# A change to a kernel

A Trainium2 kernel in raw Bass. Each change is traced through the code before it is run; then its result is given, and at the end why.

## The inputs

From the reference program:

~~~python
kernel_name = 'mk_flamingo_gated_d1_seqx_r4_3ddd8d'
~~~

The reference program's inputs, by name, type and shape:

~~~text
x: float32 [4, 512, 512]
ctx_2048: float32 [4, 1601, 512]
g_xattn: float32 [1]
g_ffn: float32 [1]
L0_ffn_w_gate: float32 [1408, 512]
L0_ffn_w_up: float32 [1408, 512]
L0_ffn_w_down: float32 [512, 1408]
L0_ffn_up_reorder_index: int32 [512]
L0_ffn_down_reorder_index: int32 [1408]
~~~

## The kernel

This version passes the check below. Parts that the changes do not touch are left out, as marked.

~~~python
import concourse.bass as bass
from concourse import mybir
from contextlib import ExitStack
def flamingo_gated_block(nc, x_d, ctx_d, gx_d, gf_d, wg_d, wu_d, wd_d, didx_d, out_d):
    nc.disable_value_cache = True
    f32, f16, bf16, i32 = mybir.dt.float32, mybir.dt.float16, mybir.dt.bfloat16, mybir.dt.int32
    ALU = mybir.AluOpType
    ACT = mybir.ActivationFunctionType
    AX = mybir.AxisListType
    B, S, D = x_d.shape
    SK = ctx_d.shape[1]
    I = wg_d.shape[0]
    P = 128
    H = 16
    HD = D // H
    SCALE = HD ** -0.5
    MASKED = -10000.0
    QT = S // P
    NG, GH = 4, 4
    GALL = B * NG
    NEAR = SK - S
    NT = (SK + P - 1) // P
    KT = [(P * t, min(P, SK - P * t)) for t in range(NT)]
    Q0 = [max(0, P * t - NEAR) for t in range(NT)]
    DT = NEAR // P
    BAND = P - NEAR % P
    VW = HD + 1
    ST = 3 * HD + 1
    IT = I // P
    DC = D // P
    GC = 4
    CW = I // GC
    FP8_MAX = 448.0
    EXP_BITS = 0x7F800000
    MIN_EXP, ROUND = 2.0 ** -6, 1.5 * 2.0 ** 20
    MIN_SIZE, SIZE_ROUND = 2.0 ** -6 * (1.0 + 2.0 ** -16), 2.0 ** 20 - 1.0
    MIN_ROUND = 16384.234375
    NEG = -1.0e30
    EPS = 1e-5
    NP = 6
    LAG = 2
    NR = 4
    NJ = 2 * IT + DC
    PAIRS = GH // 2
    STEPS = PAIRS * NT
    SPB = NG * STEPS
    HALVES = ((0, P // 2), (P // 2, P))
# ... lines 48 to 57 left out
    CH = len(chunks)
    assert CH == STEPS
    AHEAD = 6
    def max_job_at(at):
        gg, j = divmod(at + AHEAD, STEPS)
        return (gg + 1, j) if gg + 1 < GALL else None
    STAGE_AT, SUMS_AT, SUF_AT, FINISH_AT, MT_AT = {6: 1, 10: 2, 12: 3, 13: 4, 19: 0}, 6, 8, STEPS - AHEAD, 23
    NORM_AT, X_STATS_AT, OUT_STATS_AT = (8, 9, 14, 16), (12, 13, 14, 15), (6, 7, 8, 9)
    PARTS = (1, 2, 3, 4, 0)
    LAST = GALL * STEPS
    ROWS_AT, UP_AT, HIDDEN_AT, DOWN_AT = 5, (7, 9, 11, 13), 23, 25
    HC = (IT + 1) // 2
    H_COLS = (slice(0, HC * P), slice(HC * P, I))
    TILES = B * QT
    TAIL = TILES - QT
    TILE_STEPS, TILE_PERIOD = 27, 22
    END = LAST + 8
    def tile_base(n):
        return STEPS * (n + NG) + 15 if n < TAIL - 3 else LAST - 1 - TILE_PERIOD * (TAIL - n)
    def with_mask(n):
        return n == TAIL - 1
    def sized(n):
        return n + 1 if n < TAIL - 1 else n
    def tiles_at(at):
        now = [(n, at - tile_base(n)) for n in range(TAIL) if 0 <= at - tile_base(n) < TILE_STEPS]
        if at == LAST + 7:
            return [(TAIL - 1, DOWN_AT)]
        return [(n, k) for n, k in now if (n, k) != (TAIL - 1, DOWN_AT)]
    PERIOD, NORM_ROWS, ROW_STATS, SCALE_ROWS, ROUND_ROWS, TURN_ROWS, KEEP_ROWS = 20, 0, 17, 58, 61, 43, 89
    UP, GATE, BEND, GATE_UP, HIDDEN = (49, 62, 62, 68), (102, 105, 107, 112), (102, 112, 113, 117), (72, 84, 84, 84), (106, 113, 114, 123)
    HIDDEN_STATS, SCALE_HIDDEN, ROUND_HIDDEN, TURN_HIDDEN, KEEP_HIDDEN = 124, (127, 138), (127, 142), 96, 144
    DOWN, OUT, ADD_OUT, LAST_OUT = 109, 165, 143, 218
    TAIL_END = 219 + PERIOD * (QT - 1)
    def tail_at(at):
        return [(n, at - PERIOD * (n - TAIL)) for n in range(TAIL, TILES)]
    def before_in_set(n):
        return n - 1 if n < TAIL else n - 2
    def weight_base(j):
        return 1 + 7 * j if j < DC else 1 + 7 * DC + 19 * (j - DC) // 5
    def weight_turn_at(j):
        return weight_base(j) + (8 if j < DC else 4)
    def turned_at(at):
        pp, rest = divmod(at - 4, NT)
        return pp - 1 if rest == 0 and 1 <= pp <= GALL * PAIRS else None
    banks, before_in_bank, latest, dve_count, act_count = {}, {}, {}, {}, {}
    spare, last_in, before_values, slots = {}, {}, {}, []
    def fits_one_bank(job):
        return job[0] in ("turn", "suf", "shift", "rows", "down", "stage") or job[0] == "weight" and job[1] >= DC
    def spare_bank(at):
        pp = min((at - LAG) // NT, GALL * PAIRS - 1)
        rest = (at - LAG) % NT
        if at < LAG + 1 or rest in (0, NT - 1) and at < LAST + LAG:
            return None
        return 2 + (pp + 1) % 2
    FIRST_BANKS = {1: None, 2: None, 3: 1, 4: 0, 0: 2}
    def numbered(*job, at=None, alone=None):
        one = spare_bank(at) if at is not None and fits_one_bank(job) else alone
        if one is not None and one in last_in:
            last_at, last_job = last_in[one]
            if at - last_at < 2 and "weight" in (job[0], last_job[0]):
                one = None
        if alone is not None:
            banks[job] = one
        elif one is not None:
            last_in[one] = (at, job)
            banks[job], spare[job] = one, min((at - LAG) // NT, GALL * PAIRS - 1)
        elif job[0] in ("rows", "up", "hidden", "down") and job[1] >= TAIL:
            banks[job] = 2 * (sum(1 for other in banks if other[0] in ("rows", "up", "hidden", "down") and other[1] >= TAIL) % 4)
        else:
            banks[job] = 4 + 2 * (len(slots) % 2)
            slots.append(job)
        before_in_bank[job] = latest.get(banks[job])
        latest[banks[job]] = job
        if job[0] not in ("weight", "shift", "rows", "hidden") and not (job[0] == "up" and job[1] >= TAIL):
            dve_count[job] = len(dve_count) + 1
        if job[0] in ("weight", "shift", "rows", "hidden") or job[0] == "up" and job[1] < TILES - QT:
            act_count[job] = len(act_count) + 1
    for part in PARTS:
        numbered("stage", 0, part, alone=FIRST_BANKS[part])
# ... lines 137 to 143 left out
    for at in range(END):
        gg, u = divmod(at, STEPS)
        if LAG <= at < LAST + LAG and (at - LAG) % NT == 0:
            before_values[(at - LAG) // NT] = latest.get(2 + (at - LAG) // NT % 2)
        if max_job_at(at) is not None:
            numbered("max", *max_job_at(at), at=at)
        if gg + 2 < GALL and u in STAGE_AT:
            numbered("stage", gg + 2, STAGE_AT[u], at=at)
        if turned_at(at) is not None:
            numbered("turn", turned_at(at), at=at)
        if gg < GALL and u == SUF_AT:
# ... lines 155 to 157 left out
        for n, k in tiles_at(at):
            if k == ROWS_AT:
                numbered("rows", n, at=at)
            if k in UP_AT:
                numbered("up", n, UP_AT.index(k), at=at)
            if k == HIDDEN_AT:
                numbered("hidden", n, at=at)
            if k == DOWN_AT:
                numbered("down", n, at=at)
        for j in range(NJ):
# ... lines 168 to 171 left out
    for at in range(TAIL_END):
        for n, k in tail_at(at):
            if k == TURN_ROWS:
                numbered("rows", n)
            for c in range(GC):
                if k == UP[c]:
                    numbered("up", n, c)
            if k == TURN_HIDDEN:
                numbered("hidden", n)
            if k == DOWN:
                numbered("down", n)
    with ExitStack() as ctx:
        def sb(name, shape, dt=f32):
            return ctx.enter_context(nc.sbuf_tensor(name, shape, dt))
        def sem(name):
            return ctx.enter_context(nc.semaphore(name))
# ... lines 188 to 232 left out
        den = sb("den", [P, 2, QT, 2])
        scs = sb("scs", [P, QT, 8])
        wsc = sb("wsc", [P, 2, 3])
        hmax = sb("hmax", [P, GC])
        warm = sb("warm", [P, QT])
        ff = sb("ff", [P, 4 * I])
        t_q0, t_T0 = sb("t_q0", [P, I], bf16), sb("t_T0", [P, I], bf16)
        diag = sb("diag", [P, P])
        t_g = (ff[:, 0:I], kstf[0][:, 0:I])
        t_u = (ff[:, I:2 * I], kstf[0][:, I:2 * I])
        t_v = (ff[:, 2 * I:3 * I], kstf[1][:, 0:I])
        t_m = (ff[:, 3 * I:4 * I], kstf[1][:, I:2 * I])
        t_q = (t_q0[:, :], pr[:, 0:2, :].rearrange("p a n -> p (a n)").bitcast(bf16)[:, 0:I])
        t_T = (t_T0[:, :], pr[:, 2:4, :].rearrange("p a n -> p (a n)").bitcast(bf16)[:, 0:I])
        def tile_set(n):
            return 1 if n >= TAIL and n % 2 == 0 else 0
        vfl = vf[:, :, :, :].rearrange("p t h d -> p (t h d)")
        def rows_of(n):
            if n >= TAIL:
                at = 3 * D * (n - TAIL)
                v, m = vfl[:, at:at + D], vfl[:, at + D:at + 2 * D]
                q, T = (vfl[:, at + 2 * D + D // 2 * i:at + 2 * D + D // 2 * (i + 1)].bitcast(bf16) for i in range(2))
                return v, v, m, q, T.rearrange("p (c n) -> p c n", c=DC)
            e = tile_set(n)
            return (t_v[e][:, 0:D], t_v[e][:, D:2 * D], t_m[e][:, 0:D], t_q[e][:, 0:D],
                    t_T[e][:, 0:D].rearrange("p (c n) -> p c n", c=DC))
        def out_rows(n):
            return t_g[0][:, 0:D] if n < TAIL else rows_of(n)[2]
        def weight_job(j):
            if j < DC:
                return (t_g[0], t_u[0])[j % 2], (t_m[0], t_v[0])[j % 2], (t_q[0], t_T[0])[j % 2]
            i, half_of = (j - DC) % NR // 2, slice((j - DC) % 2 * D, (j - DC) % 2 * D + D)
            return (t_g[0], t_u[0])[i][:, half_of], (t_m[0], t_v[0])[i][:, half_of], (t_q[0], t_T[0])[j % 2][:, 0:D]
        ps = ctx.enter_context(nc.psum_tensor("ps", [P, 8, 512], f32))
        def bank16(n, dt):
            return ps[:, n, :].bitcast(dt)
        def bank(job):
            return banks[job]
        def slot(job):
            return ps[:, bank(job):bank(job) + (1 if job in spare else 2), :].rearrange("p a b -> p (a b)")
        consts, gin, idx_in = sem("consts"), sem("gin"), sem("idx_in")
        gate_mm, gate_th, ps_clear = sem("gate_mm"), sem("gate_th"), sem("ps_clear")
        wrow_in = [sem(f"wrow_in{i}") for i in range(NR)]
        wscale_ready, w_added, wdn_in = sem("wscale_ready"), sem("w_added"), [sem(f"wdn_in{o}") for o in range(DC)]
        wq_ready, wT_mm, wrow_used, diag_ready = (sem(n) for n in ("wq_ready", "wT_mm", "wrow_used", "diag_ready"))
        dve_s, ones_in, vones_in = sem("dve_s"), [sem("ones_in0"), sem("ones_in1")], sem("vones_in")
        x_in, ksrc_in, vf_in = [sem(f"x_in{t}") for t in range(QT)], sem("ksrc_in"), [sem(f"vf_in{t}") for t in range(NT)]
        var_ready, rstd_ready, varf_ready, rstdf_ready = sem("var_ready"), sem("rstd_ready"), sem("varf_ready"), sem("rstdf_ready")
        dve_free, act_free = sem("dve_free"), sem("act_free")
        xl_ready, st_mm, hi_done = sem("xl_ready"), sem("st_mm"), sem("hi_done")
        suf_mm, cw_ready, vsum_ready = sem("suf_mm"), sem("cw_ready"), sem("vsum_ready")
        nmr_ready, nmrf_ready, rows_normed, near_in = sem("nmr_ready"), sem("nmrf_ready"), sem("rows_normed"), sem("near_in")
        stk = [[sem(f"stk{i}_{r}") for r in range(GH)] for i in range(2)]
        mx_mm, m_ready, mT_mm = sem("mx_mm"), sem("m_ready"), sem("mT_mm")
        mrow_in = [sem("mrow_in0"), sem("mrow_in1")]
        w_done, qk_mm, ex_done, pv_done = sem("w_done"), sem("qk_mm"), sem("ex_done"), sem("pv_done")
        o_ev, o_tr, upd_ready, xs_done = sem("o_ev"), sem("o_tr"), sem("upd_ready"), sem("xs_done")
        rscale_ready, rows_scaled, qx_added, qx_ready, qxT_mm = (
            sem(n) for n in ("rscale_ready", "rows_scaled", "qx_added", "qx_ready", "qxT_mm"))
        g_ready, hT_half = sem("g_ready"), sem("hT_half")
        gu_mm, th_done, gated, gu_ready, v_ready = sem("gu_mm"), sem("th_done"), sem("gated"), sem("gu_ready"), sem("v_ready")
        hscale_ready, hidden_scaled, qt_added, qt_ready, qtT_mm, dn_mm = (
            sem(n) for n in ("hscale_ready", "hidden_scaled", "qt_added", "qt_ready", "qtT_mm", "dn_mm"))
        rows_sized, hidden_sized = sem("rows_sized"), sem("hidden_sized")
        y_done, out_st = sem("y_done"), [sem(f"out_st{t}") for t in range(QT)]
        block = ctx.enter_context(nc.Block())
        STK = 6 * 16
        def unit(gg, u, j):
            return 2 * (gg * STEPS + u) + j
        def load_x(sp, b):
            for qt in range(QT):
                if b >= 3:
                    sp.wait_ge(out_st[qt], 16 * (b - 2))
                sp.dma_start(xs[:, b % 3, qt, :], x_d[b, qt * P:(qt + 1) * P, :]).then_inc(x_in[qt], 16)
        def load_keys(sp, gg):
            b, g = divmod(gg, NG)
            if gg >= 1:
                sp.wait_ge(st_mm, len(PARTS) * gg - 1)
            cols = slice(g * P, (g + 1) * P)
            n = (NT - 1) * P
            sp.dma_start(ksrc[:, 0:NT - 1, :], ctx_d[b, 0:n, cols].rearrange("(t p) d -> p t d", p=P)).then_inc(ksrc_in, 16)
            sp.dma_start(ksrc[0:SK - n, NT - 1, :], ctx_d[b, n:SK, cols]).then_inc(ksrc_in, 16)
        def load_values(sp, b, t):
            k0, kn = KT[t]
            if b >= 1:
                last = unit(b * NG - 1, STEPS - NT + t, 1)
                sp.wait_ge(pv_done, last + 1)
            sp.dma_start(vf[0:kn, t, :, 0:HD], ctx_d[b, k0:k0 + kn, :].rearrange("p (h d) -> p h d", h=H)).then_inc(vf_in[t], 16)
        def load_near(sp, b):
            if b >= 1:
                sp.wait_ge(suf_mm, b * NG)
            sp.dma_start(near[:, :, :, :].rearrange("p t h d -> p t (h d)"),
                         ctx_d[b, NEAR:SK, :].rearrange("(t p) d -> p t d", p=P)).then_inc(near_in, 16)
        def load_down(sp, o):
            if o >= 2:
                sp.wait_ge(wq_ready, o - 1)
            sp.dma_start(weight_job(o)[0], wd_d[o * P:(o + 1) * P, :]).then_inc(wdn_in[o], 16)
        def put_heads(sp, gg, i):
            s = gg % 2
            if gg >= 2:
                sp.wait_ge(qk_mm, unit(gg - 2, i * NT + NT - 1, 1) + 1)
            for r in (2 * i, 2 * i + 1):
                rows = slice(HD * r, HD * r + HD)
                for part in range(3):
                    sp.dma_start(kst[s][HD * part:HD * part + HD, r, :], (kTh, kTl, kTh)[part][rows, s, :]).then_inc(stk[s][r], 16)
                    sp.dma_start(qst[s][HD * part:HD * part + HD, r, :], (qTh, qTh, qTl)[part][rows, s, :]).then_inc(stk[s][r], 16)
        def put_out(sp, n):
            b, qt = divmod(n, QT)
            sp.wait_ge(y_done, n + 1)
            sp.dma_start(out_d[b, qt * P:(qt + 1) * P, :], xs[:, b % 3, qt, :]).then_inc(out_st[qt], 16)
# ... lines 343 to 398 left out
        def gather_rows(pool, j):
            i = (j - DC) % NR
            pool.wait_ge(wq_ready, j - NR + 1 if j >= DC + NR else DC - 1 + (j >= DC + 2))
            nc.gpsimd.indirect_dma_start(
                out=weight_job(j)[0], out_offset=None, in_=(wg_d if j % 2 == 0 else wu_d)[:, :],
                in_offset=bass.IndirectOffsetOnAxis(ap=idx[:, (j - DC) // 2:(j - DC) // 2 + 1], axis=0)).then_inc(wrow_in[i], 16)
        def weight_quant(pool, j):
            rows, m, q = weight_job(j)
            pool.wait_ge(w_added, j + 1)
            if j >= 2:
                pool.wait_ge(wT_mm, j - 1)
            nc.gpsimd.tensor_tensor(q, rows, m, ALU.subtract).then_inc(wq_ready, 1)
        def round_rows(pool, n):
            _, v, m, q, _ = rows_of(n)
            pool.wait_ge(qx_added, n + 1)
            if n >= 1:
                pool.wait_ge(qtT_mm, 2 * (before_in_set(n) + 1))
            nc.gpsimd.tensor_tensor(q, v, m, ALU.subtract).then_inc(qx_ready, 1)
        def gate_up(pool, n, c):
            e, cols = tile_set(n), slice(c * CW, (c + 1) * CW)
            if n < TAIL:
                pool.wait_ge(act_free, act_count["up", n, c])
                nc.gpsimd.tensor_tensor(t_u[e][:, cols], t_u[e][:, cols], wsb[:, I + c * CW:I + (c + 1) * CW],
                                        ALU.mult).then_inc(gated, 1)
                pool.wait_ge(gated, GC * n + c + 1)
                pool.wait_ge(dve_free, dve_count["up", n, c])
                nc.gpsimd.tensor_tensor(t_u[e][:, cols], t_u[e][:, cols], t_g[e][:, cols], ALU.mult).then_inc(gu_ready, 1)
            else:
                pool.wait_ge(th_done, GC * n + c + 1)
                if c == 0:
                    pool.wait_ge(v_ready, GC * (before_in_set(n) + 1))
                nc.gpsimd.tensor_tensor(t_u[e][:, cols], t_v[e][:, cols], wsb[:, I + c * CW:I + (c + 1) * CW],
                                        ALU.mult).then_inc(gu_ready, 1)
        def round_hidden(pool, n, half_of):
            e, cols = tile_set(n), H_COLS[half_of]
            pool.wait_ge(qt_added, 2 * n + half_of + 1)
            pool.wait_ge(qxT_mm, n + 1)
            nc.gpsimd.tensor_tensor(t_q[e][:, cols], t_v[e][:, cols], t_m[e][:, cols], ALU.subtract).then_inc(qt_ready, 1)
        def add_hidden(pool, n):
            b, qt = divmod(n, QT)
            pool.wait_ge(dve_free, dve_count["down", n])
            nc.gpsimd.tensor_tensor(xs[:, b % 3, qt, :], xs[:, b % 3, qt, :], out_rows(n), ALU.add).then_inc(y_done, 1)
        def add_update(pool, pp):
            b, h = pp // (NG * PAIRS), 2 * (pp % (NG * PAIRS))
            cols = slice(h * HD, (h + 2) * HD)
            pool.wait_ge(upd_ready, pp + 1)
            nc.gpsimd.tensor_tensor(xs[:, b % 3, :, cols], xs[:, b % 3, :, cols],
                                    upd[:, :, :, :].rearrange("p t h d -> p t (h d)"), ALU.add).then_inc(xs_done, 1)
        def row_std(pool, b):
            pool.wait_ge(var_ready, b + 1)
            if b >= 1:
                pool.wait_ge(xl_ready, QT * NG * b)
            nc.gpsimd.tensor_tensor(rstd[:, :], ve[:, :], half[:, :], ALU.pow).then_inc(rstd_ready, 1)
        def out_row_std(pool, b):
            pool.wait_ge(varf_ready, b + 1)
            nc.gpsimd.tensor_tensor(rstdf[:, :], ve[:, :], half[:, :], ALU.pow).then_inc(rstdf_ready, 1)
        def value_sums(pool, gg):
            b, g = divmod(gg, NG)
            heads = slice(GH * g, GH * g + GH)
            pool.wait_ge(near_in, 16 * (b + 1))
            if gg >= 1:
                pool.wait_ge(suf_mm, gg)
            nc.gpsimd.tensor_copy(vsum[:, 2, :, :], near[:, 3, heads, :]).then_inc(vsum_ready, 1)
            nc.gpsimd.tensor_tensor(vsum[:, 1, :, :], near[:, 2, heads, :], near[:, 3, heads, :], ALU.add).then_inc(vsum_ready, 1)
            pool.wait_ge(vsum_ready, 3 * gg + 2)
            nc.gpsimd.tensor_tensor(vsum[:, 0, :, :], near[:, 1, heads, :], vsum[:, 1, :, :], ALU.add).then_inc(vsum_ready, 1)
        def masked_count(pool, gg):
            pool.wait_ge(w_done, gg + 1)
            nc.gpsimd.tensor_tensor(cw[:, gg % 2, :, :], w[:, gg % 2, :, :], count[:, :].unsqueeze(2).broadcast_to([P, QT, GH]),
                                    ALU.mult).then_inc(cw_ready, 1)
        @block.gpsimd
        def _(pool):
# ... lines 471 to 502 left out
            for at in range(END):
                gg, u = divmod(at, STEPS)
                if turned_at(at) is not None:
                    add_update(pool, turned_at(at))
                if NG <= gg < GALL and gg % NG == 0 and u == 11:
                    out_row_std(pool, gg // NG - 1)
                if at == LAST + 6:
                    out_row_std(pool, B - 1)
                if gg < GALL - NG and gg % NG == 1 and u == 18:
# ... lines 512 to 516 left out
                for n, k in tiles_at(at):
                    if k == 4:
                        round_rows(pool, n)
                    if k - 1 in UP_AT:
                        gate_up(pool, n, UP_AT.index(k - 1))
                    if k in (20, 21):
                        round_hidden(pool, n, k - 20)
                    if k == DOWN_AT:
                        add_hidden(pool, n)
                for j in range(NJ):
# ... lines 527 to 541 left out
        def weight_scale(act, j):
            rows = weight_job(j)[0]
            act.wait_ge(wscale_ready, j + 1)
            nc.scalar.activation(rows, rows, ACT.Copy, scale=wsc[:, j % 2, 2:3]).then_inc(wrow_used, 1)
            if j >= 1:
                act.wait_ge(wT_mm, j)
            nc.scalar.activation(diag[:, :], idf[:, :], ACT.Copy, scale=wsc[:, j % 2, 1:2]).then_inc(diag_ready, 1)
        def weight_keep(act, j):
            act.wait_ge(wT_mm, j + 1)
# ... lines 551 to 562 left out
        def stage_cols(part):
            return (0, S) if part == 0 else (512 * (part - 1), min(512 * part, SK))
        def stage_high(act, gg, part):
            c0, c1 = stage_cols(part)
            act.wait_ge(st_mm, len(PARTS) * gg + PARTS.index(part) + 1)
            if gg >= 2 and part == PARTS[0]:
                for r in range(GH):
                    act.wait_ge(stk[gg % 2][r], (gg // 2) * STK)
            to = qTh if part == 0 else kTh
            nc.scalar.copy(to[:, gg % 2, c0:c1], slot(("stage", gg, part))[:, 0:c1 - c0]).then_inc(hi_done, 1)
        def norm_cols(act, gg, tiles):
            b, g = divmod(gg, NG)
            act.wait_ge(nmr_ready, b + 1)
            if gg >= 1:
                act.wait_ge(st_mm, len(PARTS) * gg)
            for qt in tiles:
                nc.scalar.activation(xlg[:, qt, :], xs[:, b % 3, qt, g * P:(g + 1) * P], ACT.Identity, bias=nmr[:, qt:qt + 1],
                                     scale=rstd[:, qt:qt + 1]).then_inc(xl_ready, 1)
        def shift_copy(act, gg):
            act.wait_ge(mT_mm, gg + 1)
            if gg >= 1:
                act.wait_ge(mrow_in[(gg - 1) % 2], ((gg - 1) // 2 + 1) * 16)
            nc.scalar.copy(mrow[:, :], slot(("shift", gg)).bitcast(f16)[0:GH, 0:S]).then_inc(act_free, 1)
        def put_shift(act, gg):
            act.wait_ge(act_free, act_count["shift", gg])
            nc.scalar.dma_start(qst[gg % 2][ST - 1:ST, :, :], mrow[:, :]).then_inc(mrow_in[gg % 2], 16)
        def masked_weight(act, gg):
            act.wait_ge(m_ready, gg + 1)
            if gg >= 2:
                act.wait_ge(dve_free, dve_count["suf", gg - 2])
                act.wait_ge(cw_ready, gg - 1)
            nc.scalar.activation(w[:, gg % 2, :, :], m16[:, gg % 2, :, :], ACT.Exp, bias=cneg[:, 0:1],
                                 scale=SCALE).then_inc(w_done, 1)
        def out_copy(act, pp):
            act.wait_ge(pv_done, 2 * (pp + 1) * NT)
            if pp >= 1:
                act.wait_ge(o_tr, pp)
            nc.scalar.copy(oT[0:64 + VW, :], ps[0:64 + VW, 2 + pp % 2, :]).then_inc(o_ev, 1)
        def exps(act, gg, u):
            t = u % NT
            kn, q0 = KT[t][1], Q0[t]
            for j in range(2):
                n = unit(gg, u, j)
                act.wait_ge(qk_mm, n + 1)
                if n >= NP:
                    act.wait_ge(pv_done, n - NP + 1)
                nc.scalar.activation(pr[0:kn, n % NP, q0:S], ps[0:kn, j, q0:S], ACT.Exp, scale=SCALE).then_inc(ex_done, 1)
        def norm_rows(act, n):
            b, qt = divmod(n, QT)
            act.wait_ge(nmrf_ready, b + 1)
            if 1 <= n < TAIL:
                act.wait_ge(qt_ready, 2 * (before_in_set(n) + 1))
            if n == 0:
                act.wait_ge(wq_ready, NJ)
            nc.scalar.activation(rows_of(n)[0], xs[:, b % 3, qt, :], ACT.Identity, bias=nmrf[:, qt:qt + 1],
                                 scale=rstdf[:, qt:qt + 1]).then_inc(rows_normed, 1)
        def scale_rows(act, n):
            xc, v, m = rows_of(n)[0:3]
            act.wait_ge(rscale_ready, n + 1)
            if n < TAIL - 1:
                nc.scalar.activation(m, xc, ACT.Abs, scale=scs[:, n % QT, 2:3]).then_inc(rows_sized, 1)
            nc.scalar.activation(v, xc, ACT.Copy, scale=scs[:, n % QT, 2:3]).then_inc(rows_scaled, 1)
            if n >= TAIL:
                act.wait_ge(rows_scaled, n + 1)
                nc.scalar.activation(m, v, ACT.Abs, scale=SIZE_ROUND).then_inc(rows_sized, 1)
        def turn_rows(act, n):
            act.wait_ge(qxT_mm, n + 1)
            if 1 <= n < TAIL:
                act.wait_ge(dn_mm, before_in_set(n) + 1)
            nc.scalar.copy(rows_of(n)[4], bank16(bank(("rows", n)), bf16)[:, 0:D].rearrange("p (c n) -> p c n", c=DC)).then_inc(act_free, 1)
        def take_up(act, n, c):
            act.wait_ge(gu_mm, GC * n + c + 1)
            if n >= 1 and c == 0:
                act.wait_ge(v_ready, GC * (before_in_set(n) + 1))
            nc.scalar.activation(t_u[tile_set(n)][:, c * CW:(c + 1) * CW], ps[:, bank(("up", n, c)) + 1, 0:CW], ACT.Copy,
                                 scale=scs[:, n % QT, 3:4]).then_inc(act_free, 1)
        def bend_gate(act, n, c):
            e, cols = tile_set(n), slice(c * CW, (c + 1) * CW)
            if n < TAIL:
                act.wait_ge(dve_free, dve_count["up", n, c])
                nc.scalar.activation(t_v[e][:, cols], t_g[e][:, cols], ACT.Tanh, scale=0.5).then_inc(th_done, 1)
            else:
                act.wait_ge(g_ready, GC * (n - TAIL) + c + 1)
                if c == 0:
                    act.wait_ge(qt_ready, 2 * (before_in_set(n) + 1))
                nc.scalar.activation(t_v[e][:, cols], t_g[e][:, cols], ACT.Silu).then_inc(th_done, 1)
        def scale_hidden(act, n, half_of):
            v, m = t_v[tile_set(n)][:, H_COLS[half_of]], t_m[tile_set(n)][:, H_COLS[half_of]]
            act.wait_ge(hscale_ready, n + 1)
            if n >= 1 and half_of == 0:
                act.wait_ge(qt_ready, 2 * (before_in_set(n) + 1))
            if n < TAIL - 1:
                nc.scalar.activation(m, v, ACT.Abs, scale=scs[:, n % QT, 6:7]).then_inc(hidden_sized, 1)
            nc.scalar.activation(v, v, ACT.Copy, scale=scs[:, n % QT, 6:7]).then_inc(hidden_scaled, 1)
            if n >= TAIL:
                act.wait_ge(hidden_scaled, 2 * n + half_of + 1)
                nc.scalar.activation(m, v, ACT.Abs, scale=SIZE_ROUND).then_inc(hidden_sized, 1)
        def turn_hidden(act, n):
            to = t_T[tile_set(n)].rearrange("p (c n) -> p c n", c=IT)
            k = bank(("hidden", n))
            act.wait_ge(qtT_mm, 2 * n + 1)
            if n >= 1:
                act.wait_ge(dn_mm, before_in_set(n) + 1)
            nc.scalar.copy(to[:, 0:HC, :], bank16(k, bf16)[:, 0:HC * P].rearrange("p (c n) -> p c n", n=P)).then_inc(hT_half, 1)
            act.wait_ge(qtT_mm, 2 * n + 2)
            nc.scalar.copy(to[:, HC:IT, :],
                           bank16(k + 1, bf16)[:, 0:(IT - HC) * P].rearrange("p (c n) -> p c n", n=P)).then_inc(act_free, 1)
        @block.scalar
        def _(act):
            act.wait_ge(consts, 14)
            nc.scalar.activation(warm[:, :], half[:, :], ACT.Tanh)
# ... lines 674 to 677 left out
            act.wait_ge(gate_mm, 1)
            nc.scalar.activation(tg[:, :], ps[:, 3, 0:2], ACT.Tanh).then_inc(gate_th, 1)
            norm_cols(act, 1, range(QT))
            shift_copy(act, 0)
# ... lines 682 to 685 left out
            for at in range(END):
# ... lines 687 to 689 left out
                if gg < GALL:
                    exps(act, gg, u)
                if turned_at(at + 2) is not None:
                    out_copy(act, turned_at(at + 2))
                if gg + 1 < GALL and u == MT_AT:
# ... lines 695 to 697 left out
                if gg + 2 < GALL and u in NORM_AT:
                    norm_cols(act, gg + 2, [NORM_AT.index(u)])
                for n, k in tiles_at(at):
                    if k == 0:
# ... lines 702 to 706 left out
                    if k in UP_AT:
                        take_up(act, n, UP_AT.index(k))
                    if k - 1 in UP_AT:
                        bend_gate(act, n, UP_AT.index(k - 1))
                    if k in (17, 18):
                        scale_hidden(act, n, k - 17)
                    if k == HIDDEN_AT:
                        turn_hidden(act, n)
                for j in range(NJ):
# ... lines 716 to 719 left out
            for at in range(TAIL_END):
                for n, k in tail_at(at):
                    if k == NORM_ROWS:
                        norm_rows(act, n)
                    if k == SCALE_ROWS:
                        scale_rows(act, n)
                    if k == KEEP_ROWS:
                        turn_rows(act, n)
                    for c in range(GC):
                        if k == BEND[c]:
                            bend_gate(act, n, c)
                    for half_of in range(2):
                        if k == SCALE_HIDDEN[half_of]:
                            scale_hidden(act, n, half_of)
                    if k == KEEP_HIDDEN:
                        turn_hidden(act, n)
        def taken(pe, before):
            if before in dve_count:
                pe.wait_ge(dve_free, dve_count[before])
            if before in act_count:
                pe.wait_ge(act_free, act_count[before])
        def free_slot(pe, job):
            before = before_in_bank[job]
            if job in spare:
                if spare[job] >= 1:
                    pe.wait_ge(o_ev, spare[job])
            elif before is None:
                if banks[job] < 4 and job[0] != "stage":
                    pe.wait_ge(ex_done, 2 * LAST)
                    pe.wait_ge(o_ev, GALL * PAIRS)
                    for last_job in last_spare if banks[job] == 2 else ():
                        taken(pe, last_job)
                return
            if before is None:
                return
            if before[0] == "up" and before[1] >= TAIL:
                pe.wait_ge(v_ready, GC * before[1] + before[2] + 1)
            taken(pe, before)
        def stage_turn(pe, gg, part):
            job = ("stage", gg, part)
            free_slot(pe, job)
            to = slot(job)
            if part == 0:
                pe.wait_ge(xl_ready, QT * (gg + 1))
                for qt in range(QT):
                    last = nc.tensor.transpose(to[:, qt * P:(qt + 1) * P], xlg[:, qt, :], idf[:, :])
            else:
                if part == 1:
                    pe.wait_ge(ksrc_in, 32 * (gg + 1))
                c0, c1 = stage_cols(part)
                for t in range(NT):
                    k0, kn = KT[t]
                    if c0 <= k0 < c1:
                        last = nc.tensor.transpose(to[:, k0 - c0:k0 - c0 + kn], ksrc[0:kn, t, :], idf[0:kn, 0:kn])
            last.then_inc(st_mm, 1)
        def max_turn(pe, gg, j):
            job = ("max", gg, j)
            hp, qt, c, k0, k1 = chunks[j]
            free_slot(pe, job)
            if j == 0:
                pe.wait_ge(hi_done, len(PARTS) * (gg + 1))
            d0 = NEAR + P * qt
            lo, hi = max(k0, d0), min(k1, d0 + P)
# ... lines 783 to 792 left out
        def shift_turn(pe, gg):
            job = ("shift", gg)
            free_slot(pe, job)
            pe.wait_ge(m_ready, gg + 1)
            for qt in range(QT):
                last = nc.tensor.transpose(slot(job).bitcast(f16)[0:GH, qt * P:(qt + 1) * P], m16[:, gg % 2, qt, :], idh[:, :])
            last.then_inc(mT_mm, 1)
# ... lines 800 to 812 left out
        def out_turn(pe, pp):
            job = ("turn", pp)
            free_slot(pe, job)
            pe.wait_ge(o_ev, pp + 1)
            n = 64 + VW
            for qt in range(QT):
                last = nc.tensor.transpose(slot(job)[:, qt * n:(qt + 1) * n], oT[0:n, qt * P:(qt + 1) * P], idf[0:n, 0:n])
            last.then_inc(o_tr, 1)
        def scores(pe, gg, u):
# ... lines 822 to 829 left out
            for j in range(2):
# ... lines 831 to 835 left out
                for a, e in halves:
                    last = nc.tensor.matmul(ps[a:e, j, q0:S], kst[s][0:ST, r, k0 + a:k0 + e], qst[s][0:ST, r, q0:S],
                                            start=True, stop=(t < DT))
                if t >= DT:
                    m0 = NEAR % P if t == DT else 0
                    n_m = min(P - m0, S - q0)
                    for a, e in halves:
                        last = nc.tensor.matmul(ps[a:e, j, q0:q0 + n_m], idb[:, a:e], maskT[:, m0:m0 + n_m], start=False, stop=True)
                last.then_inc(qk_mm, 1)
        def values(pe, gg, u):
# ... lines 846 to 863 left out
        def rows_turn(pe, n):
            job, q = ("rows", n), rows_of(n)[3]
            free_slot(pe, job)
            pe.wait_ge(qx_ready, n + 1)
            for c in range(DC):
                last = nc.tensor.transpose(bank16(bank(job), bf16)[:, c * P:(c + 1) * P], q[:, c * P:(c + 1) * P], idb[:, :])
            last.then_inc(qxT_mm, 1)
# ... lines 871 to 884 left out
        def hidden_turn(pe, n):
            job, q = ("hidden", n), t_q[tile_set(n)]
            free_slot(pe, job)
            for i, cs in enumerate((range(HC), range(HC, IT))):
                pe.wait_ge(qt_ready, 2 * n + i + 1)
                for c in cs:
                    last = nc.tensor.transpose(bank16(bank(job) + i, bf16)[:, (c - cs[0]) * P:(c - cs[0] + 1) * P],
                                               q[:, c * P:(c + 1) * P], idb[:, :])
                last.then_inc(qtT_mm, 1)
        def down_turn(pe, n):
            job, qtT = ("down", n), t_T[tile_set(n)].rearrange("p (c n) -> p c n", c=IT)
            free_slot(pe, job)
            pe.wait_ge(hT_half, n + 1)
            for c in range(IT):
                if c == HC:
                    pe.wait_ge(act_free, act_count["hidden", n])
                for a, e in HALVES:
                    last = nc.tensor.matmul(ps[a:e, bank(job), :], qtT[:, c, a:e], wdn[:, c, :], start=(c == 0), stop=(c == IT - 1))
            last.then_inc(dn_mm, 1)
        def weight_turn(pe, j):
            job, q = ("weight", j), weight_job(j)[2]
            free_slot(pe, job)
            pe.wait_ge(wq_ready, j + 1)
            n = bank(job)
            quant = (q.rearrange("p (c n) -> p c n", c=DC) if j >= DC else q.rearrange("p (n c) -> p c n", c=IT))
            for c in range(DC if j >= DC else IT):
                nc.tensor.transpose(bank16(n + c // 8, bf16)[:, (c % 8) * P:(c % 8 + 1) * P], quant[:, c, :], idb[:, :])
            pe.wait_ge(diag_ready, j + 1)
            nc.tensor.matmul(ps[:, n + (j < DC), 512 - P:512], onesf[:, :], diag[:, :], start=True, stop=True).then_inc(wT_mm, 1)
        @block.tensor
        def _(pe):
# ... lines 916 to 920 left out
            pe.wait_ge(gin, 32)
            nc.tensor.matmul(ps[:, 3, 0:2], onesf[0:1, :], gates[0:1, :], start=True, stop=True).then_inc(gate_mm, 1)
            for j in range(CH):
                max_turn(pe, 0, j)
# ... lines 925 to 970 left out
            def __init__(self, dve):
                self.dve, self.n = dve, 0
            def step(self, ins):
                ins.then_inc(dve_s, 1)
                self.n += 1
                return ins
            def settle(self):
                self.dve.wait_ge(dve_s, self.n)
        def take_exponent(s, v, m):
            s.step(nc.vector.tensor_scalar(m.bitcast(i32), v.bitcast(i32), EXP_BITS, None, ALU.bitwise_and))
        def make_rounder(s, m):
            s.settle()
            s.step(nc.vector.tensor_scalar(m, m, MIN_EXP, ROUND, ALU.max, ALU.mult))
        def scale_size(s, m):
            s.step(nc.vector.tensor_scalar(m, m, MIN_SIZE, SIZE_ROUND, ALU.max, ALU.mult))
        def add_rounder(s, v, m):
            s.settle()
            return nc.vector.tensor_tensor(v, v, m, ALU.add)
# ... lines 989 to 1001 left out
        def weight_exponent(dve, s, j):
            rows, m, _ = weight_job(j)
            dve.wait_ge(wrow_used, j + 1)
            if j >= 2:
                dve.wait_ge(wq_ready, j - 1)
            take_exponent(s, rows, m)
        def weight_add(dve, s, j):
            rows, m, _ = weight_job(j)
            add_rounder(s, rows, m).then_inc(w_added, 1)
        def row_stats(s, b, qt):
            s.step(nc.vector.bn_stats(stat[:, qt, :], xs[:, b % 3, qt, :]))
        def row_variance(dve, s, to):
            s.settle()
            dve.nop(nofuse=True)
            for qt in range(QT):
                s.step(nc.vector.bn_aggr(to[:, qt, :], stat[:, qt, :]))
            s.settle()
            return nc.vector.tensor_scalar(ve[:, :], to[:, :, 1], EPS, None, ALU.add)
        def norm_stats(dve, s, b, qt):
            dve.wait_ge(x_in[qt], 16 * (b + 1))
            row_stats(s, b, qt)
        def norm_variance(dve, s, b):
            if b >= 2:
                dve.wait_ge(rstdf_ready, b - 1)
            row_variance(dve, s, mv).then_inc(var_ready, 1)
        def out_stats(dve, s, b, qt):
            dve.wait_ge(xs_done, (b + 1) * NG * PAIRS)
            row_stats(s, b, qt)
        def last_stats(dve, s, g, qt):
            b = B - 1
            dve.wait_ge(xs_done, (b * NG + g + 1) * PAIRS)
            s.step(nc.vector.bn_stats(part[:, qt, g, :], xs[:, b % 3, qt, g * P:(g + 1) * P]))
        def last_variance(dve, s):
            s.settle()
            dve.nop(nofuse=True)
            for qt in range(QT):
                s.step(nc.vector.bn_aggr(mvf[:, qt, :], part[:, qt, :, :].rearrange("p g n -> p (g n)")))
            s.settle()
            nc.vector.tensor_scalar(ve[:, :], mvf[:, :, 1], EPS, None, ALU.add).then_inc(varf_ready, 1)
        def out_variance(dve, s, b):
            row_variance(dve, s, mvf).then_inc(varf_ready, 1)
        def norm_shift(dve, b):
            dve.wait_ge(rstd_ready, b + 1)
            if b >= 1:
                dve.wait_ge(xl_ready, QT * NG * b)
            nc.vector.scalar_tensor_tensor(nmr[:, :], mv[:, :, 0], -1.0, rstd[:, :], ALU.mult, ALU.mult).then_inc(nmr_ready, 1)
        def out_shift(dve, b):
            dve.wait_ge(rstdf_ready, b + 1)
            if b >= 1:
                dve.wait_ge(rows_normed, QT * b)
            nc.vector.scalar_tensor_tensor(nmrf[:, :], mvf[:, :, 0], -1.0, rstdf[:, :], ALU.mult, ALU.mult).then_inc(nmrf_ready, 1)
        def stage_low(dve, gg, part):
            c0, c1 = stage_cols(part)
            dve.wait_ge(hi_done, len(PARTS) * gg + PARTS.index(part) + 1)
            hi, lo = (qTh, qTl) if part == 0 else (kTh, kTl)
            nc.vector.tensor_tensor(lo[:, gg % 2, c0:c1], slot(("stage", gg, part))[:, 0:c1 - c0], hi[:, gg % 2, c0:c1],
                                    ALU.subtract).then_inc(dve_free, 1)
        def max_reduce(dve, gg, j):
            hp, qt, c, k0, k1 = chunks[j]
            dve.wait_ge(mx_mm, gg * CH + j + 1)
            if gg >= 1 and j == 0:
                dve.wait_ge(m_ready, gg)
            both = slot(("max", gg, j)).rearrange("p (a b) -> p a b", a=2)
            nc.vector.tensor_reduce(mch[:, qt, 2 * hp:2 * hp + 2, c], both[:, :, 0:k1 - k0], AX.X, ALU.max).then_inc(dve_free, 1)
        def max_finish(dve, s, gg):
            dve.wait_ge(dve_free, dve_count["max", gg, CH - 1])
            if gg >= 2:
                dve.wait_ge(mT_mm, gg - 1)
                dve.wait_ge(w_done, gg - 1)
            s.step(nc.vector.tensor_reduce(mg[:, :, :], mch[:, :, :, :], AX.X, ALU.max))
            s.settle()
            s.step(nc.vector.tensor_tensor(mg[:, :, :], mg[:, :, :], floor[:, :, :], ALU.max))
            s.settle()
            nc.vector.tensor_scalar(m16[:, gg % 2, :, :], mg[:, :, :], -1.0, None, ALU.mult).then_inc(m_ready, 1)
        def suffix_weigh(dve, gg):
            dve.wait_ge(suf_mm, gg + 1)
            dve.wait_ge(w_done, gg + 1)
            nc.vector.tensor_tensor(sw[:, :, :].rearrange("p t (h d) -> p (t h) d", h=GH),
                                    slot(("suf", gg))[:, 0:S].rearrange("p (n d) -> p n d", d=HD),
                                    w[:, gg % 2, :, :].rearrange("p t h -> p (t h)").unsqueeze(2).broadcast_to([P, QT * GH, HD]),
                                    ALU.mult).then_inc(dve_free, 1)
        def join_out(dve, s, pp):
            gg, i = divmod(pp, PAIRS)
# ... lines 1085 to 1104 left out
            nc.vector.scalar_tensor_tensor(upd[:, :, :, :].rearrange("p t h d -> p (t h) d"),
                                           cmb[:, :, :, :].rearrange("p t h d -> p (t h) d"), tg[:, 0:1],
                                           den[:, 1, :, :].rearrange("p t h -> p (t h)").unsqueeze(2).broadcast_to([P, QT * 2, HD]),
                                           ALU.mult, ALU.mult).then_inc(upd_ready, 1)
            dve.wait_ge(upd_ready, pp + 1)
        def rows_stats(dve, s, n):
            b, qt = divmod(n, QT)
            sc, xc = scs[:, qt, :], rows_of(n)[0]
            dve.wait_ge(rows_normed, n + 1)
            s.step(nc.vector.tensor_reduce(sc[:, 0:1], xc, AX.X, ALU.max, apply_absolute_value=True))
            s.settle()
            s.step(nc.vector.tensor_scalar(sc[:, 1:2], sc[:, 0:1], 1.0 / FP8_MAX, None, ALU.mult))
            s.settle()
            s.step(nc.vector.tensor_scalar(sc[:, 3:4], sc[:, 1:2], 0.5 if n < TAIL else -1.0, None, ALU.mult))
            nc.vector.reciprocal(sc[:, 2:3], sc[:, 1:2]).then_inc(rscale_ready, 1)
        def round_negated(dve, v, m, q, added, count, ready):
            nc.vector.scalar_tensor_tensor(v, m, MIN_ROUND, v, ALU.max, ALU.add).then_inc(added, 1)
            dve.wait_ge(added, count)
            for sem_of, value in ready:
                dve.wait_ge(sem_of, value)
            return nc.vector.scalar_tensor_tensor(q, m, MIN_ROUND, v, ALU.max, ALU.subtract)
# ... lines 1126 to 1131 left out
            if with_mask(n):
                dve.wait_ge(rows_scaled, n + 1)
                take_exponent(s, v, m)
                s.settle()
                make_rounder(s, m)
            else:
                dve.wait_ge(rows_sized, sized(n))
                scale_size(s, m)
                dve.wait_ge(rows_scaled, n + 1)
            add_rounder(s, v, m).then_inc(qx_added, 1)
        def gate_scaled(dve, s, n, c):
            e, cols = tile_set(n), slice(c * CW, (c + 1) * CW)
            dve.wait_ge(gu_mm, GC * n + c + 1)
            if 1 <= n < TAIL + 2 and c == 0:
                dve.wait_ge(y_done, before_in_set(n) + 1)
            nc.vector.scalar_tensor_tensor(t_g[e][:, cols], ps[:, bank(("up", n, c)), 0:CW], scs[:, n % QT, 1:2] if n < TAIL else scs[:, n % QT, 3:4],
                                           wsb[:, cols], ALU.mult, ALU.mult).then_inc(dve_free if n < TAIL else g_ready, 1)
        def hidden_chunk(dve, s, n, c):
            e, cols = tile_set(n), slice(c * CW, (c + 1) * CW)
            dve.wait_ge(th_done, GC * n + c + 1)
            dve.wait_ge(gu_ready, GC * n + c + 1)
            if n < TAIL:
                nc.vector.scalar_tensor_tensor(t_v[e][:, cols], t_v[e][:, cols], 1.0, t_u[e][:, cols],
                                               ALU.add, ALU.mult).then_inc(v_ready, 1)
            else:
                nc.vector.scalar_tensor_tensor(t_v[e][:, cols], ps[:, bank(("up", n, c)) + 1, 0:CW], scs[:, n % QT, 3:4],
                                               t_u[e][:, cols], ALU.mult, ALU.mult).then_inc(v_ready, 1)
            dve.wait_ge(v_ready, GC * n + c + 1)
            s.step(nc.vector.tensor_reduce(hmax[:, c:c + 1], t_v[e][:, cols], AX.X, ALU.max, apply_absolute_value=True))
        def hidden_stats(dve, s, n):
            sc = scs[:, n % QT, :]
            s.settle()
            s.step(nc.vector.tensor_reduce(sc[:, 4:5], hmax[:, :], AX.X, ALU.max))
            s.settle()
            s.step(nc.vector.tensor_scalar(sc[:, 5:6], sc[:, 4:5], 1.0 / FP8_MAX, None, ALU.mult))
            s.settle()
            if n < TAIL:
                s.step(nc.vector.tensor_scalar(sc[:, 7:8], sc[:, 5:6], tg[:, 1:2], None, ALU.mult))
            else:
                s.step(nc.vector.tensor_scalar(sc[:, 7:8], sc[:, 5:6], tg[:, 1:2], -1.0, ALU.mult, ALU.mult))
            nc.vector.reciprocal(sc[:, 6:7], sc[:, 5:6]).then_inc(hscale_ready, 1)
        def hidden_round(dve, s, n, half_of):
            v, m = t_v[tile_set(n)][:, H_COLS[half_of]], t_m[tile_set(n)][:, H_COLS[half_of]]
            if n >= TAIL:
                dve.wait_ge(hidden_sized, 2 * (sized(n) - 1) + half_of + 1)
                ready = [(qt_ready, 2 * n + half_of)]
                if half_of == 0:
                    ready.append((qtT_mm, 2 * (before_in_set(n) + 1)))
                round_negated(dve, v, m, t_q[tile_set(n)][:, H_COLS[half_of]], qt_added, 2 * n + half_of + 1, ready).then_inc(qt_ready, 1)
                return
            if with_mask(n):
                dve.wait_ge(hidden_scaled, 2 * n + half_of + 1)
                if half_of == 0:
                    dve.wait_ge(qt_ready, 2 * (before_in_set(n) + 1))
                take_exponent(s, v, m)
                s.settle()
# ... lines 1188 to 1193 left out
        def out_scaled(dve, s, n):
            s.settle()
            dve.wait_ge(dn_mm, n + 1)
            nc.vector.scalar_tensor_tensor(out_rows(n), ps[:, bank(("down", n)), :], scs[:, n % QT, 7:8], wdb[:, :],
                                           ALU.mult, ALU.mult).then_inc(dve_free, 1)
        def last_out(dve, n):
            b, qt = divmod(n, QT)
            dve.wait_ge(dve_free, dve_count["down", n])
            dve.wait_ge(y_done, n)
            nc.vector.tensor_tensor(xs[:, b % 3, qt, :], xs[:, b % 3, qt, :], out_rows(n), ALU.add).then_inc(y_done, 1)
        @block.vector
        def _(dve):
            nc.vector.memset(ps[:, 2:4, :], 0.0).then_inc(ps_clear, 1)
            dve.wait_ge(consts, 14)
            s = Steps(dve)
# ... lines 1209 to 1222 left out
            for at in range(END):
                gg, u = divmod(at, STEPS)
                if gg + 1 < GALL and u == FINISH_AT:
                    max_finish(dve, s, gg + 1)
                if max_job_at(at) is not None:
                    max_reduce(dve, *max_job_at(at))
                if gg + 2 < GALL and u in STAGE_AT:
                    stage_low(dve, gg + 2, STAGE_AT[u])
                if turned_at(at) is not None:
                    join_out(dve, s, turned_at(at))
                if gg < GALL and u == SUF_AT:
                    suffix_weigh(dve, gg)
                if NG <= gg < GALL and gg % NG == 0:
                    if u in OUT_STATS_AT:
                        out_stats(dve, s, gg // NG - 1, OUT_STATS_AT.index(u))
                    if u == 10:
                        out_variance(dve, s, gg // NG - 1)
                    if u == 12:
                        out_shift(dve, gg // NG - 1)
                if GALL - NG < gg < GALL and u in OUT_STATS_AT:
                    last_stats(dve, s, gg % NG - 1, OUT_STATS_AT.index(u))
                if at == LAST + 6:
                    for qt in range(QT):
                        last_stats(dve, s, NG - 1, qt)
                    last_variance(dve, s)
                if at == LAST + 7:
                    out_shift(dve, B - 1)
                if gg < GALL - NG and gg % NG == 1 and u in X_STATS_AT:
# ... lines 1251 to 1301 left out
_INS = ['x', 'ctx_2048', 'g_xattn', 'g_ffn', 'L0_ffn_w_gate', 'L0_ffn_w_up', 'L0_ffn_w_down', 'L0_ffn_down_reorder_index']
def kernel(**inputs):
# ... lines 1304 to 1309 left out
    for name in _INS:
        a = np.ascontiguousarray(inputs[name])
        arrays[f"in_{name}"] = a
        args.append(nc.dram_tensor(f"in_{name}", a.shape, mb.dt.from_np(a.dtype), kind="ExternalInput").ap())
    out = nc.dram_tensor("out_0", inputs['x'].shape, mb.dt.float32, kind="ExternalOutput").ap()
# ... lines 1315 to 1318 left out
~~~

## The check

Each version is built for the chip and then run in the instruction-level simulator with its race detector on. The run must end, and the outputs must be finite and agree with the reference within bounds. A version can fail by a data race, a semaphore race, a deadlock, NaN or inf, wrong values, a read of memory that it has not written, or a refusal by the build. The simulator fills memory that was never written with NaN and refuses most reads of bytes that still belong to an earlier tile.

## Change 1, to the kernel above

~~~diff
--- before.py
+++ after.py
@@ -80,13 +80,18 @@
         return n + 1 if n < TAIL - 1 else n
     def tiles_at(at):
         now = [(n, at - tile_base(n)) for n in range(TAIL) if 0 <= at - tile_base(n) < TILE_STEPS]
+        if at == LAST + 5:
+            return [(TAIL - 1, HIDDEN_AT)]
         if at == LAST + 7:
             return [(TAIL - 1, DOWN_AT)]
-        return [(n, k) for n, k in now if (n, k) != (TAIL - 1, DOWN_AT)]
-    PERIOD, NORM_ROWS, ROW_STATS, SCALE_ROWS, ROUND_ROWS, TURN_ROWS, KEEP_ROWS = 20, 0, 17, 58, 61, 43, 89
+        return [(n, k) for n, k in now if n < TAIL - 1 or k not in (HIDDEN_AT, DOWN_AT)]
+    PERIOD, NORM_ROWS, ROW_STATS, SCALE_ROWS, ROUND_ROWS, TURN_ROWS, KEEP_ROWS = 20, 0, 17, 58, 56, 43, 89
     UP, GATE, BEND, GATE_UP, HIDDEN = (49, 62, 62, 68), (102, 105, 107, 112), (102, 112, 113, 117), (72, 84, 84, 84), (106, 113, 114, 123)
     HIDDEN_STATS, SCALE_HIDDEN, ROUND_HIDDEN, TURN_HIDDEN, KEEP_HIDDEN = 124, (127, 138), (127, 142), 96, 144
     DOWN, OUT, ADD_OUT, LAST_OUT = 109, 165, 143, 218
+    BY_POOL = (0, 1)
+    def v_count(n, c):
+        return GC * n + c + 1 if n < TAIL else GC * TAIL + (GC - len(BY_POOL)) * (n - TAIL) + c + 1 - len(BY_POOL)
     TAIL_END = 219 + PERIOD * (QT - 1)
     def tail_at(at):
         return [(n, at - PERIOD * (n - TAIL)) for n in range(TAIL, TILES)]
@@ -289,7 +294,7 @@
         o_ev, o_tr, upd_ready, xs_done = sem("o_ev"), sem("o_tr"), sem("upd_ready"), sem("xs_done")
         rscale_ready, rows_scaled, qx_added, qx_ready, qxT_mm = (
             sem(n) for n in ("rscale_ready", "rows_scaled", "qx_added", "qx_ready", "qxT_mm"))
-        g_ready, hT_half = sem("g_ready"), sem("hT_half")
+        g_ready, hT_half, up_taken, v_pooled = (sem(n) for n in ("g_ready", "hT_half", "up_taken", "v_pooled"))
         gu_mm, th_done, gated, gu_ready, v_ready = sem("gu_mm"), sem("th_done"), sem("gated"), sem("gu_ready"), sem("v_ready")
         hscale_ready, hidden_scaled, qt_added, qt_ready, qtT_mm, dn_mm = (
             sem(n) for n in ("hscale_ready", "hidden_scaled", "qt_added", "qt_ready", "qtT_mm", "dn_mm"))
@@ -426,9 +431,13 @@
             else:
                 pool.wait_ge(th_done, GC * n + c + 1)
                 if c == 0:
-                    pool.wait_ge(v_ready, GC * (before_in_set(n) + 1))
+                    pool.wait_ge(v_ready, v_count(before_in_set(n), GC - 1))
                 nc.gpsimd.tensor_tensor(t_u[e][:, cols], t_v[e][:, cols], wsb[:, I + c * CW:I + (c + 1) * CW],
                                         ALU.mult).then_inc(gu_ready, 1)
+                if c in BY_POOL:
+                    pool.wait_ge(gu_ready, GC * n + c + 1)
+                    pool.wait_ge(up_taken, len(BY_POOL) * (n - TAIL) + BY_POOL.index(c) + 1)
+                    nc.gpsimd.tensor_tensor(t_v[e][:, cols], t_u[e][:, cols], t_g[e][:, cols], ALU.mult).then_inc(v_pooled, 1)
         def round_hidden(pool, n, half_of):
             e, cols = tile_set(n), H_COLS[half_of]
             pool.wait_ge(qt_added, 2 * n + half_of + 1)
@@ -646,6 +655,10 @@
                 if c == 0:
                     act.wait_ge(qt_ready, 2 * (before_in_set(n) + 1))
                 nc.scalar.activation(t_v[e][:, cols], t_g[e][:, cols], ACT.Silu).then_inc(th_done, 1)
+                if c in BY_POOL:
+                    act.wait_ge(th_done, GC * n + c + 1)
+                    nc.scalar.activation(t_g[e][:, cols], ps[:, bank(("up", n, c)) + 1, 0:CW], ACT.Copy,
+                                         scale=scs[:, n % QT, 3:4]).then_inc(up_taken, 1)
         def scale_hidden(act, n, half_of):
             v, m = t_v[tile_set(n)][:, H_COLS[half_of]], t_m[tile_set(n)][:, H_COLS[half_of]]
             act.wait_ge(hscale_ready, n + 1)
@@ -753,7 +766,10 @@
             if before is None:
                 return
             if before[0] == "up" and before[1] >= TAIL:
-                pe.wait_ge(v_ready, GC * before[1] + before[2] + 1)
+                if before[2] in BY_POOL:
+                    pe.wait_ge(v_pooled, len(BY_POOL) * (before[1] - TAIL) + BY_POOL.index(before[2]) + 1)
+                else:
+                    pe.wait_ge(v_ready, v_count(before[1], before[2]))
             taken(pe, before)
         def stage_turn(pe, gg, part):
             job = ("stage", gg, part)
@@ -1153,10 +1169,13 @@
             if n < TAIL:
                 nc.vector.scalar_tensor_tensor(t_v[e][:, cols], t_v[e][:, cols], 1.0, t_u[e][:, cols],
                                                ALU.add, ALU.mult).then_inc(v_ready, 1)
-            else:
+            elif c not in BY_POOL:
                 nc.vector.scalar_tensor_tensor(t_v[e][:, cols], ps[:, bank(("up", n, c)) + 1, 0:CW], scs[:, n % QT, 3:4],
                                                t_u[e][:, cols], ALU.mult, ALU.mult).then_inc(v_ready, 1)
-            dve.wait_ge(v_ready, GC * n + c + 1)
+            if n >= TAIL and c in BY_POOL:
+                dve.wait_ge(v_pooled, len(BY_POOL) * (n - TAIL) + BY_POOL.index(c) + 1)
+            else:
+                dve.wait_ge(v_ready, v_count(n, c))
             s.step(nc.vector.tensor_reduce(hmax[:, c:c + 1], t_v[e][:, cols], AX.X, ALU.max, apply_absolute_value=True))
         def hidden_stats(dve, s, n):
             sc = scs[:, n % QT, :]
~~~

### Trace

**Step 1. The hunks, in order.**
- `tiles_at`: tile `TAIL - 1`'s `HIDDEN_AT` event moves to `LAST + 5`. This feeds bank numbering, `act_count` and the engine loops.
- `ROUND_ROWS` goes from 61 to 56, which sets the place of the tail's row rounding in the Vector stream.
- `BY_POOL = (0, 1)` and `v_count` are new.
- `up_taken` and `v_pooled` are two new semaphores.
- `gate_up`, tail branch: the wait on `v_ready` uses `v_count`. For c = 0, 1 a second GpSimd multiply writes `t_v` and increments `v_pooled`.
- `bend_gate`, tail branch: for c = 0, 1 a scaled copy goes from PSUM bank `bank(("up", n, c)) + 1` into `t_g` and increments `up_taken`.
- `free_slot`: it waits on `v_pooled` or `v_ready`, by chunk.
- `hidden_chunk`: VectorE skips its product for c = 0, 1 and waits on `v_pooled`.

**Step 2. The moved hidden turn.** `tile_base(TAIL - 1)` is LAST - 23, so k = 23 fell at LAST and k = 25 at LAST + 2. The new filter removes both, and the two early returns put them back at LAST + 5 and LAST + 7.

Does the return at LAST + 5 swallow another event? Tile TAIL - 1 would be at k = 28 there, beyond `TILE_STEPS` = 27, and tile TAIL - 2 would be at k = 50. Nothing is lost, and END = LAST + 8 covers both steps.

**Step 3. Numbering after the move.** "hidden" is not in `fits_one_bank`, so it takes the next entry of `slots` in banks 4 to 7. Between LAST and LAST + 5 the other printed job is the last "turn", at 4 + LAST. It gets a spare bank and does not enter `slots`, so the bank pair does not move.

Could `act_count` get out of step with ScalarE's `act_free` increments? The remaining jobs counted there are weight, shift, rows and up. The rows and up events of TAIL - 1 are at k ≤ 13, and `norm_rows` at n == 0 already needs `wq_ready` at NJ, so the weights' turns are upstream. ScalarE reaches `turn_hidden` through the same `tiles_at`, so count and increment stay matched.

**Step 4. Cycles from the move.** ScalarE does the last `out_copy` at LAST + 2, then `turn_hidden` at LAST + 5. The down product and `add_hidden` belong to LAST + 7, and `down_turn` waits `hT_half`, which is produced earlier in stream order. `last_stats` at LAST + 6 needs `xs_done` from `add_update` at LAST + 4, which does not involve the hidden turn. The printed streams show no cycle.

**Step 5. `ROUND_ROWS` 56.** The four calls move from 61, 81, 101, 121 to 56, 76, 96, 116. Vector events crossed: `ROW_STATS` of TAIL + 2 at 57 and of TAIL + 3 at 77. For 96 to 101 and 116 to 121 none lies between: gates of TAIL end at 112, those of TAIL + 1 begin at 122, and hidden chunks of TAIL sit at 106, 113, 114, 123.

Rounding of tile n now precedes `rows_stats` of n + 2, which uses another `scs` row and other `vfl` columns. Does the wait for ScalarE close a loop? `scale_rows(n)` at 58 needs `rscale_ready`, from `rows_stats(n)` at 17. For n = TAIL + 3, ScalarE must pass the bends at 102, 112, 113, 117 before 118; their gates are issued by 112, ahead of 116. For n = TAIL + 2, ScalarE must pass `turn_rows(TAIL)` at 89, fed by the rounding at 56. No loop. Part of `rows_round` is left out.

**Step 6. `v_count` by hand.** For TAIL, c = 2 and 3 give 4·TAIL + 1 and + 2; for TAIL + 1 they give + 3 and + 4. Vector does the chunks of TAIL at 106 to 123 and of TAIL + 1 from 126, so the increments come in that order.

Which printed waits still use the old form? Only `take_up`, which is called from `tiles_at` with n < TAIL, where both formulas agree.

**Step 7. The new ScalarE copy.** `act.wait_ge(g_ready, ...)` follows `gate_scaled`, which waited `gu_mm` for the same chunk; `take_up` uses that count for the same bank read. The up bank is therefore filled, and VectorE has finished with the gate bank.

`scs[:, n % QT, 3:4]` is a Vector write carried by `dve_s`. Is it landed? For TAIL, the `s.settle()` in `rows_stats(TAIL + 1)` at 37 covers it before the gate at 102. For TAIL + 3 (statistics at 77), the settle in `hidden_stats(TAIL)` at 124 precedes its first gate at 162. `g_ready` passes this on to ScalarE.

The copy overwrites `t_g`, which Silu has just read; `act.wait_ge(th_done, GC * n + c + 1)` orders that on the same engine. ScalarE may read PSUM, and a `[P, 1]` scale is an ordinary ACTIVATE operand.

**Step 8. The new GpSimd product.** All operands are SBUF, as the Trainium skill's PSUM page requires of GpSimd. The first multiply writes `t_u` from Silu's `t_v`. `pool.wait_ge(gu_ready, GC * n + c + 1)` covers both its write of `t_u` and its read of `t_v`; `up_taken` covers `t_g`. Counts: TAIL waits 1 and 2, TAIL + 3 waits 7 and 8, one increment per copy in that order.

Values: `t_g` is up·scs3 and `t_u` is silu·w, so the product equals the old Vector result, the sign in scs3 included.

**Step 9. Reuse of the buffers by tile n + 2.** `gate_scaled(n + 2, 0)` rewrites `t_g` at 142 for n = TAIL, with no direct wait on GpSimd. Can it overtake the pooled read? Chunks 0 and 1 of TAIL on VectorE wait `v_pooled` at 106 and 113, earlier in the same stream. It cannot.

`gate_up(n + 2, 0)` rewrites `t_u` after `v_ready` reaches 4·TAIL + 2. That increment comes from chunk 3, issued after Vector passed both `v_pooled` waits, so GpSimd's own reads are finished too. `scale_hidden` rewrites `t_v` behind `hscale_ready`, which follows the reductions.

**Step 10. Bank release.** The tail jobs run rows0, u00, u01, u02, rows1, u03, u10 over four slots, so u03 follows u00 and u10 follows u01. `free_slot` for u03 waits `v_pooled` ≥ 1 and for u10 ≥ 2. Each implies `up_taken`, hence the end of ScalarE's bank read, and `g_ready`, the end of Vector's. Chunks 2 and 3 keep `v_ready`, from the Vector read itself.

Does u03 wait on something behind itself? `v_pooled` 1 needs gate c0 (102), bend c0 (102) and the GpSimd chunk at 72, none needing u03. For u10, bend c1 at 112 has `turn_rows(TAIL + 1)` at 109 ahead of it, needing rows1, which precedes u03. Neither closes a cycle.

**Step 11. Weighing.** The riskiest new access is the overwrite of `t_g` from PSUM with its later reuse by tile n + 2. It is closed by the `th_done` wait, the `up_taken` wait and `dve.wait_ge(v_pooled, ...)` in `hidden_chunk`. The reordered rounding crosses only independent statistics, and the moved hidden turn keeps its slot and count. The left-out parts of `rows_round`, `hidden_round` and `up_turn` leave some doubt. The forecast is a pass.

Verdict before the run: it passes the check (chance of passing: 87 in 100).

### Result

The version passed the check. It also gave the right result on a Trainium2 chip.

## Why change 1 passed

A near version failed with a semaphore race:

~~~text
SemaphoreRace: Pool (I-1488) increments semaphore 191:v_ready from 52 to 53 and is not ordered after DVE (I-18229)'s wait for it >= 52, which can be met by DVE (I-18227) (incremented it to 52) and also by this update: on hardware the wait may pass after either.
~~~

From that version to this one:

~~~diff
--- before.py
+++ after.py
@@ -91,4 +91,6 @@
     DOWN, OUT, ADD_OUT, LAST_OUT = 109, 165, 143, 218
     BY_POOL = (0, 1)
+    def v_count(n, c):
+        return GC * n + c + 1 if n < TAIL else GC * TAIL + (GC - len(BY_POOL)) * (n - TAIL) + c + 1 - len(BY_POOL)
     TAIL_END = 219 + PERIOD * (QT - 1)
     def tail_at(at):
@@ -293,5 +295,5 @@
         rscale_ready, rows_scaled, qx_added, qx_ready, qxT_mm = (
             sem(n) for n in ("rscale_ready", "rows_scaled", "qx_added", "qx_ready", "qxT_mm"))
-        g_ready, hT_half, up_taken = sem("g_ready"), sem("hT_half"), sem("up_taken")
+        g_ready, hT_half, up_taken, v_pooled = (sem(n) for n in ("g_ready", "hT_half", "up_taken", "v_pooled"))
         gu_mm, th_done, gated, gu_ready, v_ready = sem("gu_mm"), sem("th_done"), sem("gated"), sem("gu_ready"), sem("v_ready")
         hscale_ready, hidden_scaled, qt_added, qt_ready, qtT_mm, dn_mm = (
@@ -430,5 +432,5 @@
                 pool.wait_ge(th_done, GC * n + c + 1)
                 if c == 0:
-                    pool.wait_ge(v_ready, GC * (before_in_set(n) + 1))
+                    pool.wait_ge(v_ready, v_count(before_in_set(n), GC - 1))
                 nc.gpsimd.tensor_tensor(t_u[e][:, cols], t_v[e][:, cols], wsb[:, I + c * CW:I + (c + 1) * CW],
                                         ALU.mult).then_inc(gu_ready, 1)
@@ -436,5 +438,5 @@
                     pool.wait_ge(gu_ready, GC * n + c + 1)
                     pool.wait_ge(up_taken, len(BY_POOL) * (n - TAIL) + BY_POOL.index(c) + 1)
-                    nc.gpsimd.tensor_tensor(t_v[e][:, cols], t_u[e][:, cols], t_g[e][:, cols], ALU.mult).then_inc(v_ready, 1)
+                    nc.gpsimd.tensor_tensor(t_v[e][:, cols], t_u[e][:, cols], t_g[e][:, cols], ALU.mult).then_inc(v_pooled, 1)
         def round_hidden(pool, n, half_of):
             e, cols = tile_set(n), H_COLS[half_of]
@@ -765,5 +767,8 @@
                 return
             if before[0] == "up" and before[1] >= TAIL:
-                pe.wait_ge(v_ready, GC * before[1] + before[2] + 1)
+                if before[2] in BY_POOL:
+                    pe.wait_ge(v_pooled, len(BY_POOL) * (before[1] - TAIL) + BY_POOL.index(before[2]) + 1)
+                else:
+                    pe.wait_ge(v_ready, v_count(before[1], before[2]))
             taken(pe, before)
         def stage_turn(pe, gg, part):
@@ -1168,5 +1173,8 @@
                 nc.vector.scalar_tensor_tensor(t_v[e][:, cols], ps[:, bank(("up", n, c)) + 1, 0:CW], scs[:, n % QT, 3:4],
                                                t_u[e][:, cols], ALU.mult, ALU.mult).then_inc(v_ready, 1)
-            dve.wait_ge(v_ready, GC * n + c + 1)
+            if n >= TAIL and c in BY_POOL:
+                dve.wait_ge(v_pooled, len(BY_POOL) * (n - TAIL) + BY_POOL.index(c) + 1)
+            else:
+                dve.wait_ge(v_ready, v_count(n, c))
             s.step(nc.vector.tensor_reduce(hmax[:, c:c + 1], t_v[e][:, cols], AX.X, ALU.max, apply_absolute_value=True))
         def hidden_stats(dve, s, n):
~~~

The easiest place to break was the completion count of `t_v`. Chunks 0 and 1 of a tail tile are now written by GpSimd, chunks 2 and 3 still by VectorE. In this version GpSimd signals `then_inc(v_pooled, 1)` and VectorE signals `v_ready`. `v_count` renumbers the `v_ready` values, and `hidden_chunk` and `free_slot` pick the semaphore by chunk, so each counter has a single producer engine in its tail.

The near version let GpSimd increment `v_ready` too. Its message names `v_ready` going from 52 to 53 by Pool, unordered with a DVE wait for 52. With GC = 4, the old wait `GC * n + c + 1` equals 52 for n = 12, c = 3, so 53 is likely n = 13, c = 0. GpSimd's product for the next tile waits `gu_ready` and `up_taken`, neither of which follows VectorE's wait or the increment to 52 that it counts. Its increment could therefore stand in for VectorE's own, and the reduction could read `t_v` before the product lands (not run).

The rule comes from the message: a wait must not be open to an unordered increment of another producer that can stand in for the counted one. The differing lines are `then_inc(v_pooled, 1)`, `v_count` and the selected waits.

The `t_g` overwrite holds through the `th_done` and `up_taken` waits.

The trace in hindsight. The forecast was right. One reason in step 3 is too strong: `weight_quant` for the last job waits `wT_mm` only to NJ - 2, and `wq_ready` at NJ does not put the last weight turn upstream. Step 6 decided it, with steps 8 and 10: it recounts `v_count` as 4·TAIL + 1 and + 2, then + 3 and + 4, and puts those increments in one Vector stream; `v_pooled` has GpSimd alone as producer. The trace ranked the `t_g` overwrite as riskiest and did not say outright that one shared counter for two engines was the hazard, though its counts close it. Step 9 leaves out `bend_gate` of tile n + 2 rewriting `t_v`; the printed `qt_ready` wait covers chunk 0. Step 5 rested partly on left-out `rows_round`; step 11 names `hidden_round` and `up_turn` as well. The pass in simulator and on chip settles those doubts for this version.

To carry over. When part of a producer's work moves to another engine, check that no wait on the old semaphore can be met by the new engine's unordered increments in place of the counted ones; if it can, a separate counter needs the old counts and waits from the first moved increment on renumbered.
